# A change to a kernel

A Trainium2 kernel in raw Bass. Each change is traced through the code before it is run; then its result is given, and at the end why.

## The inputs

The reference program's inputs, by name, type and shape:

~~~text
dense_ctx: float32 [2048, 16]
ids: int32 [2048, 40]
tbl_0: float32 [1000, 32]
tbl_1: float32 [1250, 32]
tbl_2: float32 [1000, 32]
tbl_3: float32 [12500, 32]
tbl_4: float32 [1000, 32]
tbl_5: float32 [125000, 32]
tbl_6: float32 [12500, 32]
tbl_7: float32 [1000, 32]
tbl_8: float32 [1000, 32]
tbl_9: float32 [12500, 32]
tbl_10: float32 [12500, 32]
tbl_11: float32 [1000, 32]
tbl_12: float32 [125000, 32]
tbl_13: float32 [1000, 32]
tbl_14: float32 [125000, 32]
tbl_15: float32 [1250, 32]
tbl_16: float32 [125000, 32]
tbl_17: float32 [1250, 32]
tbl_18: float32 [1000, 32]
tbl_19: float32 [1250, 32]
tbl_20: float32 [1000, 32]
tbl_21: float32 [125000, 32]
tbl_22: float32 [125000, 32]
tbl_23: float32 [1000, 32]
tbl_24: float32 [12500, 32]
tbl_25: float32 [125000, 32]
tbl_26: float32 [1000, 32]
tbl_27: float32 [12500, 32]
tbl_28: float32 [1250, 32]
tbl_29: float32 [12500, 32]
tbl_30: float32 [1250, 32]
tbl_31: float32 [1000, 32]
tbl_32: float32 [1000, 32]
tbl_33: float32 [1000, 32]
tbl_34: float32 [1000, 32]
tbl_35: float32 [1250, 32]
tbl_36: float32 [1000, 32]
tbl_37: float32 [1250, 32]
tbl_38: float32 [1000, 32]
tbl_39: float32 [1250, 32]
W_top1: float32 [796, 512]
b_top1: float32 [512]
W_top2: float32 [512, 256]
b_top2: float32 [256]
W_top3: float32 [256, 1]
L0_rec_W: float32 [780, 32, 32]
~~~

## The kernel

This version passes the check below.

~~~python
from contextlib import ExitStack
import numpy as np
import concourse.bass as bass
from concourse import mybir
F32 = mybir.dt.float32
BF16 = mybir.dt.bfloat16
I32 = mybir.dt.int32
I16 = mybir.dt.int16
ACT = mybir.ActivationFunctionType
ALU = mybir.AluOpType
PART = 128
BATCH, FIELDS, EMB, DENSE = 2048, 40, 32, 16
HID1, HID2 = 512, 256
CHUNK = 512
CHUNKS = BATCH // CHUNK
Q = PART // EMB
GROUPS = FIELDS // Q
GATHERS = CHUNK // EMB
PAIRS = FIELDS * (FIELDS - 1) // 2
PER_KT = EMB // Q
DENSE_ROW = Q * (PER_KT - 1)
M1, M2 = HID1 // PART, HID2 // PART
def plan_quads():
    def inside(g, rs):
        others = [q for q in range(Q) if q not in rs]
        return [(r, (g, g, tuple(sorted(rs[at + 1:] + others)))) for at, r in enumerate(rs)]
    def packed(a, b, c, d):
        a, b, c, d = inside(a, [0, 1, 2]), inside(b, [3, 0, 1]), inside(c, [2, 3, 0]), inside(d, [1, 2, 3])
        return [dict(a + b[:1]), dict(b[1:] + c[:2]), dict(c[2:] + d)]
    quads = []
    for g in range(1, GROUPS):
        quads += [{r: (g, c, tuple(range(Q))) for r in range(Q)} for c in range(g)]
        if g == 1:
            a, b = inside(0, [0, 1, 2]), inside(1, [2, 3, 0])
            quads += [dict(a[:2] + b[:2]), dict(a[2:] + b[2:])]
        elif (g - 1) % Q == 0:
            quads += packed(*range(g - Q + 1, g + 1))
    return quads
QUAD = plan_quads()
QUADS = len(QUAD)
TOTAL = CHUNKS * QUADS
KT = -(-QUADS // PER_KT)
assert QUADS % PER_KT < PER_KT and sum(len(qs) for quad in QUAD for _, _, qs in quad.values()) == PAIRS
def groups_of(n):
    return {g for entry in QUAD[n].values() for g in entry[:2]}
def first_quad(g):
    return next(n for n in range(QUADS) if g in groups_of(n))
def last_quad(g):
    return [n for n in range(QUADS) if g in groups_of(n)][-1]
def halves_of(n):
    halves = []
    for half in range(2):
        there = [(r, QUAD[n][r][1]) for r in (2 * half, 2 * half + 1) if r in QUAD[n]]
        if len(there) == 2 and there[0][1] == there[1][1]:
            halves.append([(there[0][1], there[0][0], there[1][0])])
        else:
            halves.append([(c, r, r) for r, c in there])
    assert all(halves)
    return halves
ROW_SLOTS, ET_SLOTS, PROD_SLOTS = 6, 13, 3
PAIR_BANKS = 3
TRANSPOSE_AHEAD = 1
LOADS = [(0, 3), (3, 10), (10, 21), (21, 36), (36, QUADS)]
LAYERS = [(KT, M1), (M1, M2), (M2, 1)]
MLP_OUTS = M1 + M2 + 1
MLP_STEPS = [(layer_, m_, k_) for layer_, (ins_, outs_) in enumerate(LAYERS)
             for m_ in range(outs_) for k_ in range(ins_)]
def mlp_out(layer, m):
    return sum(outs for _, outs in LAYERS[:layer]) + m
HOT_ROWS = 1000
HOT_FIELDS = [0, 2, 4, 7, 8, 11, 13, 18, 20, 23, 26, 31, 32, 33, 34, 36]
PERM = HOT_FIELDS + [f for f in range(FIELDS) if f not in HOT_FIELDS]
HOT_GROUPS = len(HOT_FIELDS) // Q
HOT_COUNT = (4, 3, 2, 2)
HOTS = [(t, g) for t in range(CHUNKS) for g in range(HOT_COUNT[t])]
GATHERED = [(t, g) for t in range(CHUNKS) for g in range(HOT_COUNT[t], GROUPS)]
UNITS, PARTS_OF = 8, 3
HOT_SLOTS = 4
SPLITS = [(g, part) for g in range(HOT_GROUPS) for part in range(PARTS_OF - 1)]
def batches(steps):
    tiles = {}
    for step in steps:
        tiles.setdefault(step[1:4], []).append(step)
    cut = []
    for tile in tiles.values():
        starts = list(range(0, len(tile) - 1, 2))
        cut += [tile[a:b] for a, b in zip(starts, starts[1:] + [len(tile)])]
    return cut
def plan_sides():
    sides = {at: [] for at in range(TOTAL)}
    for h, at in ((2, 0), (3, 2)):
        for u in range(UNITS):
            sides[at + u // HOT_SLOTS].append(("hot", h, u))
    own = HOT_COUNT[0]
    units = [("hot", h, u) for h in range(own, own + HOT_COUNT[1]) for u in range(UNITS)]
    for k, unit in enumerate(units):
        sides[6 + k * (QUADS - 7) // len(units)].append(unit)
    for t in range(1, CHUNKS):
        steps = batches([("mlp", t - 1) + step for step in MLP_STEPS])
        hots = [h for h, (t_, _) in enumerate(HOTS) if t_ == t + 1]
        cycles = [at for at in range(0, TOTAL, 2) if t * QUADS <= at < (t + 1) * QUADS]
        first = 3 * M1
        blocks = steps[:first] + [(h, u) for h in hots[:1] for u in range(0, UNITS, 2)]
        blocks += steps[first:] + [(h, u) for h in hots[1:] for u in range(0, UNITS, 2)]
        for k, block in enumerate(blocks):
            at = cycles[k if hots else k * len(cycles) // len(blocks)]
            if isinstance(block, tuple):
                h, u = block
                sides[at].append(("hot", h, u))
                sides[at + 1].append(("hot", h, u + 1))
            else:
                sides[at] += block
    return sides
SIDES = plan_sides()
MADE_AHEAD = (2, 4, 4, 4)
MAKES = {at: [] for at in range(TOTAL)}
MAKES[0] = [(2, u) for u in range(HOT_SLOTS, UNITS)]
for unit in range(UNITS):
    MAKES[1 + unit // HOT_SLOTS].append((3, unit))
for side_at, items in SIDES.items():
    for item in items:
        if item[0] == "hot" and item[1] >= HOT_COUNT[0]:
            MAKES[side_at - MADE_AHEAD[side_at // QUADS]].append(item[1:])
def steps_of(at):
    steps = [item for item in SIDES[at] if item[0] == "mlp"]
    return steps, int(len(steps) > 0 and at % QUADS % PER_KT == 0)
def use_of(item):
    return ("hot", item[1]) if item[0] == "hot" else ("mlp", item[1], mlp_out(item[2], item[3]))
USES = list(dict.fromkeys([("hot", 0), ("hot", 1)] + [use_of(item) for at in SIDES for item in SIDES[at]]))
USE_BEFORE = dict(zip(USES[1:], USES))
FIRST_MADE = {unit[0]: at for at, made in MAKES.items() for unit in made if unit[1] == 0}
SHORTENED_AT = {max(at // 2 * 2 - 4, 4): h for h, at in FIRST_MADE.items() if h >= HOT_COUNT[0]}
assert len(SHORTENED_AT) == len(HOTS) - HOT_COUNT[0]
def wait(engine, semaphore, count):
    if count > 0:
        engine.wait_ge(semaphore, count)
def hots_until(t, g):
    return sum(h <= (t, g) for h in HOTS)
def gathered_until(t, g):
    return sum(h <= (t, g) for h in GATHERED)
def first_of_sum(kt, r):
    return next(n for n in range(kt * PER_KT, QUADS) if r in QUAD[n])
def last_of_sum(kt, r):
    return [n for n in range(kt * PER_KT, min((kt + 1) * PER_KT, QUADS)) if r in QUAD[n]][-1]
def build(nc, ids, bases, table, hot_ids, hot_table, dense, wt, w1, b1, w2, b2, w3, out):
    ctx = ExitStack()
    with ctx:
        def sb(name, shape, dt=F32):
            return ctx.enter_context(nc.sbuf_tensor(name, shape, dt))
        def sem(name):
            return ctx.enter_context(nc.semaphore(name))
        weights = sb("weights", [PART, QUADS, PART])
        rows = sb("rows", [PART, ROW_SLOTS, CHUNK])
        eT = sb("eT", [PART, ET_SLOTS, CHUNK])
        prods = sb("prods", [PART, PROD_SLOTS, Q, CHUNK])
        zs = sb("zs", [PART, 2, KT, CHUNK])
        h1s = sb("h1s", [PART, M1, CHUNK])
        h2s = sb("h2s", [PART, M2, CHUNK])
        y_s = sb("y_s", [PART, CHUNK // Q])
        w1s = sb("w1s", [PART, KT, HID1])
        w2s = sb("w2s", [PART, M1, HID2])
        w3s = sb("w3s", [PART, M2])
        b1s = sb("b1s", [PART, M1])
        b2s = sb("b2s", [PART, M2])
        idx = sb("idx", [PART, GROUPS, CHUNKS, GATHERS], I32)
        base = sb("base", [PART, GROUPS], I32)
        dense_s = sb("dense_s", [DENSE, CHUNK])
        ids32 = sb("ids32", [PART, Q, CHUNK], I32)
        ids16 = sb("ids16", [PART, 2, Q, CHUNK], I16)
        code = sb("code", [PART, UNITS], I32)
        hot = sb("hot", [PART, HOT_SLOTS, Q, CHUNK], BF16)
        parts = sb("parts", [PART, HOT_GROUPS - 1, PARTS_OF, Q * UNITS * EMB], BF16)
        select = sb("select", [PART, EMB + DENSE_ROW])
        place = sb("place", [DENSE, Q, EMB])
        tps = ctx.enter_context(nc.psum_tensor("tps", [PART, PAIR_BANKS, 2, CHUNK], F32))
        zps = ctx.enter_context(nc.psum_tensor("zps", [PART, CHUNK], F32))
        mlp_ps = ctx.enter_context(nc.psum_tensor("mlp_ps", [PART, CHUNK], F32))
        spare = zs[:, :, :, :].rearrange("p a k c -> p (a k c)")
        group_cols = Q * UNITS * EMB
        ids_cols = slice((HOT_GROUPS - 1) * group_cols, (HOT_GROUPS - 1) * group_cols + Q * CHUNK)
        raw_parts = [spare[:, g * group_cols:(g + 1) * group_cols] for g in range(HOT_GROUPS - 1)]
        raw_parts.append(spare[:, ids_cols.stop:ids_cols.stop + group_cols])
        spare_ids = spare[:, ids_cols].bitcast(I32)
        wide_ids = [spare_ids if h == 1 else ids32[:, :, :].rearrange("p q c -> p (q c)") for h in range(len(HOTS))]
        part_of = [[parts[:, g, part, :] for part in range(PARTS_OF)] for g in range(HOT_GROUPS - 1)]
        part_of.append([w1s[:, part, :].bitcast(BF16) for part in range(PARTS_OF)])
        between_banks = [mlp_ps[:, :]] * MLP_OUTS
        last_banks = [mlp_ps[:, :]] + [tps[:, at // 2, at % 2, :] for at in range(MLP_OUTS - 1)]
        ids_loaded = sem("ids_loaded")
        ids_based = sem("ids_based")
        rows_gathered = [sem(f"rows_gathered{s}") for s in range(ROW_SLOTS)]
        w_loaded = [sem(f"w_loaded{s}") for s in range(len(LOADS))]
        hot_ids_loaded = [sem(f"hot_ids_loaded{s}") for s in range(2)]
        hot_table_loaded = [sem(f"hot_table_loaded{g}") for g in range(HOT_GROUPS)]
        ids_short = sem("ids_short")
        rounded = sem("rounded")
        remainder = sem("remainder")
        hot_made = sem("hot_made")
        hot_used = sem("hot_used")
        hot_drained = sem("hot_drained")
        code_built = sem("code_built")
        consts_built = sem("consts_built")
        place_built = sem("place_built")
        mlp_loaded = sem("mlp_loaded")
        dense_loaded = sem("dense_loaded")
        transposed = sem("transposed")
        t_filled = sem("t_filled")
        multiplied = sem("multiplied")
        reduced = sem("reduced")
        z_drained = sem("z_drained")
        mlp_filled = sem("mlp_filled")
        mlp_drained = sem("mlp_drained")
        y_stored = sem("y_stored")
        gather_order = list(dict.fromkeys(g for _, g in GATHERED))
        def based_at(g):
            return gather_order.index(g) + 1
        def slot_free(engine, k):
            if k >= ET_SLOTS:
                t, g = divmod(k - ET_SLOTS, GROUPS)
                engine.wait_ge(multiplied, 2 * (t * QUADS + last_quad(g) + 1))
        def groups_there(engine, t, n):
            for g in sorted(groups_of(n)):
                if first_quad(g) == n and g < HOT_COUNT[t]:
                    engine.wait_ge(hot_drained, hots_until(t, g))
                elif first_quad(g) == n:
                    engine.wait_ge(transposed, gathered_until(t, g))
        block = ctx.enter_context(nc.Block())
        @block.sync
        def _(sp):
            def load_ids(h):
                t, g = HOTS[h]
                src = hot_ids[g, t].partition_broadcast(PART)
                sp.dma_start(wide_ids[h], src).then_inc(hot_ids_loaded[h % 2], 16)
            def load_dense(t):
                wait(sp, reduced, (t - 1) * QUADS + PER_KT * (KT - 1) + 1)
                sp.dma_start(dense_s[:, :], dense[:, t * CHUNK:(t + 1) * CHUNK]).then_inc(dense_loaded, 16)
            def load_weights(a, b):
                for (from_, to), loaded in list(zip(LOADS, w_loaded))[a:b]:
                    sp.dma_start(weights[:, from_:to, :], wt[:, from_:to, :]).then_inc(loaded, 16)
            def load_table(g):
                sp.dma_start(raw_parts[g], hot_table[:, g]).then_inc(hot_table_loaded[g], 16)
            sp.dma_start(idx[:], ids).then_inc(ids_loaded, 16)
            sp.dma_start(base[:], bases).then_inc(ids_loaded, 16)
            load_table(0)
            load_ids(0)
            load_table(1)
            load_ids(1)
            load_weights(0, 1)
            load_table(2)
            sp.wait_ge(ids_short, 1)
            sp.wait_ge(hot_made, 2)
            load_ids(2)
            load_table(3)
            sp.wait_ge(ids_short, 3)
            load_ids(3)
            load_weights(1, len(LOADS))
            for t in range(CHUNKS):
                for h in range(HOT_COUNT[0], len(HOTS)):
                    if HOTS[h][0] - 1 == t:
                        sp.wait_ge(ids_short, h)
                        load_ids(h)
                load_dense(t)
        @block.gpsimd
        def _(pool):
            pool.iota(code[:, :], pattern=[[1, UNITS]], base=0, channel_multiplier=UNITS).then_inc(code_built, 1)
            pool.memset(place[:, :, :], 0.0).then_inc(place_built, 1)
            pool.wait_ge(place_built, 1)
            pool.affine_select(out=place[:, :, DENSE_ROW:], in_=place[:, :, DENSE_ROW:], compare_op=ALU.not_equal,
                               fill=1.0, base=0, pattern=[[-Q, Q], [-1, Q]],
                               channel_multiplier=1).then_inc(place_built, 1)
            for k, (t, g) in enumerate(GATHERED):
                wait(pool, ids_based, based_at(g))
                wait(pool, transposed, k - ROW_SLOTS + 1)
                for m in range(GATHERS):
                    pool.indirect_dma_start(
                        rows[:, k % ROW_SLOTS, m * EMB:(m + 1) * EMB], None, table,
                        bass.IndirectOffsetOnAxis(ap=idx[:, g, t, m:m + 1], axis=0),
                    ).then_inc(rows_gathered[k % ROW_SLOTS], 16)
        @block.scalar
        def _(act):
            def split_at(g, part):
                return SPLITS.index((g, part)) + 1
            def drain_z(t, kt):
                if t == 0 and kt == 0:
                    act.wait_ge(remainder, len(SPLITS))
                act.wait_ge(reduced, t * QUADS + min((kt + 1) * PER_KT, QUADS))
                act.activation(zs[:, t % 2, kt, :], zps[:, :], ACT.Copy).then_inc(z_drained, 1)
            def drain_mlp(t, banks, layer, m):
                out_tile = mlp_out(layer, m)
                act.wait_ge(mlp_filled, t * MLP_OUTS + out_tile + 1)
                if layer < 2:
                    dst, bias = [(h1s, b1s), (h2s, b2s)][layer]
                    act.activation(dst[:, m, :], banks[out_tile], ACT.Relu,
                                   bias=bias[:, m:m + 1]).then_inc(mlp_drained, 1)
                else:
                    wait(act, y_stored, t * 16)
                    act.activation(y_s[:, :], banks[out_tile][:, 0:CHUNK // Q],
                                   ACT.Copy).then_inc(mlp_drained, 1)
                    act.wait_ge(mlp_drained, t * MLP_OUTS + MLP_OUTS)
                    act.dma_start(out[0:1, t * CHUNK:(t + 1) * CHUNK].rearrange("o (q b) -> (o q) b", q=Q),
                                  y_s[0:PART:EMB, :]).then_inc(y_stored, 16)
            def shorten(h):
                act.wait_ge(hot_ids_loaded[h % 2], 16 * (h // 2 + 1))
                wait(act, hot_made, (h - 1) * UNITS)
                act.activation(ids16[:, h % 2].rearrange("p q c -> p (q c)"), wide_ids[h],
                               ACT.Copy).then_inc(ids_short, 1)
            def round_part(g, part):
                if part == 0:
                    act.wait_ge(hot_table_loaded[g], 16)
                else:
                    act.wait_ge(remainder, split_at(g, part - 1))
                act.activation(part_of[g][part], raw_parts[g], ACT.Copy).then_inc(rounded, 1)
            def drain_hot(h):
                t, g = HOTS[h]
                act.wait_ge(hot_used, (h + 1) * UNITS)
                slot_free(act, t * GROUPS + g)
                act.activation(eT[:, (t * GROUPS + g) % ET_SLOTS, :], mlp_ps[:, :], ACT.Copy).then_inc(hot_drained, 1)
            def drain_sums(at):
                if at >= 0 and (at % QUADS == QUADS - 1 or at % QUADS % PER_KT == PER_KT - 1):
                    drain_z(at // QUADS, at % QUADS // PER_KT)
            def drain_tiles(steps):
                for _, t, layer, m, k in steps:
                    if k == LAYERS[layer][0] - 1:
                        drain_mlp(t, between_banks, layer, m)
            round_part(0, 0)
            round_part(0, 1)
            shorten(0)
            round_part(1, 0)
            shorten(1)
            round_part(1, 1)
            round_part(2, 0)
            drain_hot(0)
            shorten(2)
            drain_hot(1)
            round_part(2, 1)
            round_part(3, 0)
            round_part(3, 1)
            shorten(3)
            for at in range(0, TOTAL, 2):
                if at in SHORTENED_AT:
                    shorten(SHORTENED_AT[at])
                if at == QUADS // 2 * 2:
                    act.wait_ge(mlp_loaded, 16 * 5)
                steps, between = steps_of(at)
                if not between:
                    drain_tiles(steps)
                drain_sums(at - 1)
                if between:
                    drain_tiles(steps)
                drain_sums(at)
                for kind, *step in SIDES[at] + SIDES[at + 1]:
                    if kind == "hot" and step[1] == UNITS - 1:
                        drain_hot(step[0])
                        if step[0] == HOT_COUNT[0] - 1:
                            for dst, src in ((w1s, w1), (w2s, w2), (w3s, w3), (b1s, b1), (b2s, b2)):
                                act.dma_start(dst[:], src).then_inc(mlp_loaded, 16)
            drain_z(CHUNKS - 1, KT - 1)
            for layer, (_, outs) in enumerate(LAYERS):
                for m in range(outs):
                    drain_mlp(CHUNKS - 1, last_banks, layer, m)
            act.wait_ge(y_stored, 16 * CHUNKS)
        @block.vector
        def _(dve):
            def rest(g, part):
                dve.wait_ge(rounded, SPLITS.index((g, part)) + 1)
                if part == 1:
                    dve.wait_ge(remainder, SPLITS.index((g, 0)) + 1)
                dst = raw_parts[g] if part == 0 else part_of[g][2]
                dve.tensor_tensor(dst, raw_parts[g], part_of[g][part], ALU.subtract).then_inc(remainder, 1)
            def make_unit(h, u):
                short = h > 0 or u >= 2
                if h == 0 and u == 0:
                    dve.wait_ge(hot_ids_loaded[0], 16)
                    dve.wait_ge(code_built, 1)
                elif u == (2 if h == 0 else 0):
                    dve.wait_ge(ids_short, h + 1)
                wait(dve, hot_used, h * UNITS + u - HOT_SLOTS + 1)
                dve.tensor_scalar(hot[:, (h * UNITS + u) % HOT_SLOTS], ids16[:, h % 2] if short else ids32[:, :, :],
                                  code[:, u:u + 1], None, ALU.is_equal).then_inc(hot_made, 1)
            def transpose(k):
                t, g = GATHERED[k]
                dve.wait_ge(rows_gathered[k % ROW_SLOTS], (k // ROW_SLOTS + 1) * (16 * GATHERS))
                slot_free(dve, t * GROUPS + g)
                dve.transpose(eT[:, (t * GROUPS + g) % ET_SLOTS, :], rows[:, k % ROW_SLOTS, :]).then_inc(transposed, 1)
            dve.wait_ge(ids_loaded, 32)
            for g in gather_order:
                group = idx[:, g].rearrange("p t m -> p (t m)")
                dve.tensor_tensor(group, group, base[:, g:g + 1].to_broadcast([PART, CHUNKS * GATHERS]),
                                  ALU.add).then_inc(ids_based, 1)
            dve.memset(select[:, :], 0.0).then_inc(consts_built, 1)
            dve.wait_ge(consts_built, 1)
            for q in range(Q):
                dve.memset(select[EMB * q:EMB * (q + 1), DENSE_ROW + q:DENSE_ROW + q + 1],
                           1.0).then_inc(consts_built, 1)
            rest(0, 0)
            for u in range(2):
                make_unit(0, u)
            rest(0, 1)
            for u in range(2, UNITS):
                make_unit(0, u)
                if u == 4:
                    rest(1, 0)
            rest(1, 1)
            for u in range(UNITS):
                make_unit(1, u)
            rest(2, 0)
            for u in range(HOT_SLOTS):
                make_unit(2, u)
            rest(2, 1)
            rest(3, 0)
            done = 0
            for at in range(TOTAL):
                t, n = divmod(at, QUADS)
                ahead = min(at + TRANSPOSE_AHEAD, TOTAL - 1)
                ahead = (ahead // QUADS, max(max(groups_of(n)) for n in range(ahead % QUADS + 1)))
                while done < len(GATHERED) and GATHERED[done] <= ahead:
                    transpose(done)
                    done += 1
                groups_there(dve, t, n)
                for half, banks in enumerate(halves_of(n)):
                    pair = (2 * at + half) % PAIR_BANKS
                    dve.wait_ge(t_filled, 2 * at + half + 1)
                    for c, r, to in banks:
                        last = dve.tensor_tensor(prods[:, at % PROD_SLOTS, r:to + 1, :],
                                                 tps[:, pair, r % 2:to % 2 + 1, :],
                                                 eT[:, (t * GROUPS + c) % ET_SLOTS, :].unsqueeze(1).to_broadcast(
                                                     [PART, to - r + 1, CHUNK]),
                                                 ALU.mult)
                    last.then_inc(multiplied, 1)
                for unit in MAKES[at]:
                    make_unit(*unit)
                if at == 0:
                    rest(3, 1)
        @block.tensor
        def _(pe):
            def transform(at):
                t, n = divmod(at, QUADS)
                if t == 0 and n in [a for a, _ in LOADS]:
                    pe.wait_ge(w_loaded[[a for a, _ in LOADS].index(n)], 16)
                groups_there(pe, t, n)
                wait(pe, multiplied, 2 * at - 1)
                for half in range(2):
                    for r in (2 * half, 2 * half + 1):
                        if r in QUAD[n]:
                            part = slice(EMB * r, EMB * (r + 1))
                            slot = (t * GROUPS + QUAD[n][r][0]) % ET_SLOTS
                            last = pe.matmul(tps[:, (2 * at + half) % PAIR_BANKS, r % 2, :], weights[part, n, :],
                                             eT[part, slot, :], start=True, stop=True)
                    last.then_inc(t_filled, 1)
            def add_dense(t):
                pe.wait_ge(dense_loaded, 16 * (t + 1))
                if t == 0:
                    pe.wait_ge(place_built, 2)
                for r in range(Q):
                    pe.matmul(zps[EMB * r:EMB * (r + 1), :], place[:, r, :],
                              dense_s[:, :], start=True, stop=False)
            def reduce(at):
                t, n = divmod(at, QUADS)
                kt, slot = divmod(n, PER_KT)
                if slot == 0:
                    wait(pe, z_drained, t * KT + kt)
                    if kt == KT - 1:
                        add_dense(t)
                pe.wait_ge(multiplied, 2 * at + 2)
                for r in sorted(QUAD[n]):
                    off = DENSE_ROW - Q * slot
                    last = pe.matmul(zps[EMB * r:EMB * (r + 1), :], select[:, off:off + EMB],
                                     prods[:, at % PROD_SLOTS, r, :],
                                     start=kt < KT - 1 and n == first_of_sum(kt, r), stop=n == last_of_sum(kt, r))
                last.then_inc(reduced, 1)
            def bank_free(use):
                kind, *before = USE_BEFORE[use]
                if kind == "hot":
                    pe.wait_ge(hot_drained, before[0] + 1)
                else:
                    pe.wait_ge(mlp_drained, before[0] * MLP_OUTS + before[1] + 1)
            def look_up(h, u):
                t, g = HOTS[h]
                at = h * UNITS + u
                if u == 0 and h > 0:
                    bank_free(("hot", h))
                pe.wait_ge(hot_made, at + 1)
                for part in range(PARTS_OF):
                    if t == 0 and u == 0:
                        if part < 2:
                            pe.wait_ge(rounded, SPLITS.index((g, part)) + 1)
                        else:
                            pe.wait_ge(remainder, SPLITS.index((g, 1)) + 1)
                    for q in range(Q):
                        col = (q * UNITS + u) * EMB
                        last = pe.matmul(mlp_ps[EMB * q:EMB * (q + 1), :], part_of[g][part][:, col:col + EMB],
                                         hot[:, at % HOT_SLOTS, q, :], start=u == 0 and part == 0,
                                         stop=u == UNITS - 1 and part == PARTS_OF - 1)
                last.then_inc(hot_used, 1)
            def look_ups(at):
                for kind, *step in SIDES[at]:
                    if kind == "hot":
                        look_up(*step)
            def mlp(t, banks, layer, m, k):
                out_tile = mlp_out(layer, m)
                if k == 0 and banks is between_banks:
                    bank_free(("mlp", t, out_tile))
                if m == 0 and layer > 0:
                    pe.wait_ge(mlp_drained, t * MLP_OUTS + mlp_out(layer - 1, k) + 1)
                if layer == 0 and m == 0:
                    pe.wait_ge(z_drained, t * KT + k + 1)
                end = k == LAYERS[layer][0] - 1
                if layer < 2:
                    last = pe.matmul(banks[out_tile], [w1s, w2s][layer][:, k, m * PART:(m + 1) * PART],
                                     [zs[:, t % 2, k, :], h1s[:, k % M1, :]][layer], start=k == 0, stop=end)
                else:
                    for q in range(Q):
                        last = pe.matmul(banks[out_tile][EMB * q:EMB * q + 1, 0:CHUNK // Q], w3s[:, k:k + 1],
                                         h2s[:, k, q * CHUNK // Q:(q + 1) * CHUNK // Q], start=k == 0, stop=end)
                if end:
                    last.then_inc(mlp_filled, 1)
            for h in range(2):
                for u in range(UNITS):
                    look_up(h, u)
            pe.wait_ge(consts_built, 1 + Q)
            for at in range(0, TOTAL, 2):
                steps, between = steps_of(at)
                if at == QUADS // 2 * 2:
                    pe.wait_ge(mlp_loaded, 16 * 5)
                transform(at)
                for _, t, layer, m, k in steps[:len(steps) - between]:
                    mlp(t, between_banks, layer, m, k)
                if not steps and at > 0:
                    reduce(at - 1)
                look_ups(at)
                transform(at + 1)
                if steps:
                    reduce(at - 1)
                for _, t, layer, m, k in steps[len(steps) - between:]:
                    mlp(t, between_banks, layer, m, k)
                reduce(at)
                look_ups(at + 1)
            reduce(TOTAL - 1)
            wait(pe, mlp_drained, (CHUNKS - 1) * MLP_OUTS)
            for layer, (ins, outs) in enumerate(LAYERS):
                for k in range(ins):
                    for m in range(outs):
                        mlp(CHUNKS - 1, last_banks, layer, m, k)
def kernel(**inputs):
    import concourse.bacc as bacc
    from concourse.bass_utils import run_bass_kernel_spmd
    x = {name: np.asarray(a) for name, a in inputs.items()}
    ids = x["ids"][:, PERM].reshape(CHUNKS, GATHERS, EMB, GROUPS, Q).transpose(4, 2, 3, 0, 1)
    ids = ids.reshape(PART, GROUPS, CHUNKS, GATHERS)
    tables = [x[f"tbl_{f}"] for f in range(FIELDS)]
    first = np.cumsum([0] + [len(a) for a in tables[:-1]], dtype=np.int32)
    bases = np.repeat(first[PERM].reshape(GROUPS, Q).T, EMB, axis=0)
    hot_ids = x["ids"][:, HOT_FIELDS].reshape(CHUNKS, CHUNK, HOT_GROUPS, Q).transpose(2, 0, 3, 1)
    hot_table = np.zeros((HOT_GROUPS, Q, PART * UNITS, EMB), tables[0].dtype)
    for at, f in enumerate(HOT_FIELDS):
        hot_table[at // Q, at % Q, :HOT_ROWS] = tables[f]
    hot_table = hot_table.reshape(HOT_GROUPS, Q, PART, UNITS * EMB).transpose(2, 0, 1, 3)
    number = {}
    for a in range(FIELDS):
        for b in range(a + 1, FIELDS):
            number[a, b] = len(number)
    w = x["L0_rec_W"]
    wt = np.zeros((Q, EMB, QUADS, Q, EMB), w.dtype)
    w1 = np.zeros((KT, PART, HID1), x["W_top1"].dtype)
    for n in range(QUADS):
        for r, (g, c, qs) in QUAD[n].items():
            for q in qs:
                a, b = PERM[c * Q + q], PERM[g * Q + r]
                k = number[min(a, b), max(a, b)]
                wt[r, :, n, q, :] = w[k].T if a < b else w[k]
                w1[n // PER_KT, EMB * r + Q * (n % PER_KT) + q] = x["W_top1"][k]
    for d in range(DENSE):
        w1[KT - 1, EMB * (d // Q) + DENSE_ROW + d % Q] = x["W_top1"][PAIRS + d]
    arrays = {
        "ids": ids,
        "bases": bases,
        "table": np.concatenate(tables),
        "hot_ids": hot_ids.reshape(HOT_GROUPS, CHUNKS, Q * CHUNK),
        "hot_table": hot_table.reshape(PART, HOT_GROUPS, Q * UNITS * EMB),
        "dense": x["dense_ctx"].T,
        "wt": wt.reshape(PART, QUADS, PART),
        "w1": w1.transpose(1, 0, 2),
        "b1": x["b_top1"].reshape(M1, PART).T,
        "w2": x["W_top2"].reshape(M1, PART, HID2).transpose(1, 0, 2),
        "b2": x["b_top2"].reshape(M2, PART).T,
        "w3": x["W_top3"].reshape(M2, PART).T,
    }
    arrays = {f"in_{name}": np.ascontiguousarray(a) for name, a in arrays.items()}
    nc = bacc.Bacc("TRN2", target_bir_lowering=False, num_devices=1)
    aps = {name: nc.dram_tensor(name, a.shape, mybir.dt.from_np(a.dtype), kind="ExternalInput").ap()
           for name, a in arrays.items()}
    out = nc.dram_tensor("out_y", (BATCH, 1), F32, kind="ExternalOutput").ap()
    build(nc, aps["in_ids"], aps["in_bases"], aps["in_table"], aps["in_hot_ids"],
          aps["in_hot_table"], aps["in_dense"], aps["in_wt"],
          aps["in_w1"], aps["in_b1"], aps["in_w2"], aps["in_b2"], aps["in_w3"], out.rearrange("b o -> o b"))
    r = run_bass_kernel_spmd(nc, [arrays], core_ids=[0])
    return r.results[0]["out_y"]
~~~

## The check

Each version is built for the chip and then run in the instruction-level simulator with its race detector on. The run must end, and the outputs must be finite and agree with the reference within bounds. A version can fail by a data race, a semaphore race, a deadlock, NaN or inf, wrong values, a read of memory that it has not written, or a refusal by the build. The simulator fills memory that was never written with NaN and refuses most reads of bytes that still belong to an earlier tile.

## Change 1, to the kernel above

~~~diff
--- before.py
+++ after.py
@@ -71,8 +71,8 @@
 HOT_FIELDS = [0, 2, 4, 7, 8, 11, 13, 18, 20, 23, 26, 31, 32, 33, 34, 36]
 PERM = HOT_FIELDS + [f for f in range(FIELDS) if f not in HOT_FIELDS]
 HOT_GROUPS = len(HOT_FIELDS) // Q
-HOT_COUNT = (4, 3, 2, 2)
-HOTS = [(t, g) for t in range(CHUNKS) for g in range(HOT_COUNT[t])]
+HOT_COUNT = (4, 4, 2, 2)
+HOTS = [(t, g) for t in range(CHUNKS) for g in ((3, 0, 1, 2) if t == 1 else range(HOT_COUNT[t]))]
 GATHERED = [(t, g) for t in range(CHUNKS) for g in range(HOT_COUNT[t], GROUPS)]
 UNITS, PARTS_OF = 8, 3
 HOT_SLOTS = 4
@@ -86,6 +86,7 @@
         starts = list(range(0, len(tile) - 1, 2))
         cut += [tile[a:b] for a, b in zip(starts, starts[1:] + [len(tile)])]
     return cut
+CYCLES = [at for t in range(CHUNKS) for at in [(t * QUADS,)] + [(t * QUADS + n, t * QUADS + n + 1) for n in range(1, QUADS, 2)]]
 def plan_sides():
     sides = {at: [] for at in range(TOTAL)}
     for h, at in ((2, 0), (3, 2)):
@@ -98,21 +99,28 @@
     for t in range(1, CHUNKS):
         steps = batches([("mlp", t - 1) + step for step in MLP_STEPS])
         hots = [h for h, (t_, _) in enumerate(HOTS) if t_ == t + 1]
-        cycles = [at for at in range(0, TOTAL, 2) if t * QUADS <= at < (t + 1) * QUADS]
+        twos = [cycle[0] for cycle in CYCLES if len(cycle) == 2 and cycle[0] // QUADS == t]
         first = 3 * M1
         blocks = steps[:first] + [(h, u) for h in hots[:1] for u in range(0, UNITS, 2)]
         blocks += steps[first:] + [(h, u) for h in hots[1:] for u in range(0, UNITS, 2)]
-        for k, block in enumerate(blocks):
-            at = cycles[k if hots else k * len(cycles) // len(blocks)]
+        for at, block in zip(twos, blocks):
             if isinstance(block, tuple):
                 h, u = block
                 sides[at].append(("hot", h, u))
                 sides[at + 1].append(("hot", h, u + 1))
             else:
                 sides[at] += block
+    for k, n in enumerate(EARLY_AT):
+        sides[(CHUNKS - 1) * QUADS + n].append(("mlp", CHUNKS - 1, 0, 0, k))
     return sides
+EARLY_AT = (37, 39, 41, 43, 45, 51)
 SIDES = plan_sides()
-MADE_AHEAD = (2, 4, 4, 4)
+EARLY = [("mlp", CHUNKS - 1, 0, 0, k) for k in range(len(EARLY_AT))]
+def by_scalar(h, u):
+    return HOTS[h][0] == 1 and u not in (1, 4, 7) or HOTS[h][0] > 1 and u % 2 == 1
+def made_until(h, u, scalar):
+    return sum(by_scalar(h_, u_) == scalar for h_ in range(len(HOTS)) for u_ in range(UNITS) if (h_, u_) <= (h, u))
+MADE_AHEAD = 4
 MAKES = {at: [] for at in range(TOTAL)}
 MAKES[0] = [(2, u) for u in range(HOT_SLOTS, UNITS)]
 for unit in range(UNITS):
@@ -120,22 +128,21 @@
 for side_at, items in SIDES.items():
     for item in items:
         if item[0] == "hot" and item[1] >= HOT_COUNT[0]:
-            MAKES[side_at - MADE_AHEAD[side_at // QUADS]].append(item[1:])
+            MAKES[max(side_at - MADE_AHEAD, min(side_at, 4))].append(item[1:])
 def steps_of(at):
-    steps = [item for item in SIDES[at] if item[0] == "mlp"]
-    return steps, int(len(steps) > 0 and at % QUADS % PER_KT == 0)
+    return [item for item in SIDES[at] if item[0] == "mlp"]
 def use_of(item):
     return ("hot", item[1]) if item[0] == "hot" else ("mlp", item[1], mlp_out(item[2], item[3]))
 USES = list(dict.fromkeys([("hot", 0), ("hot", 1)] + [use_of(item) for at in SIDES for item in SIDES[at]]))
 USE_BEFORE = dict(zip(USES[1:], USES))
 FIRST_MADE = {unit[0]: at for at, made in MAKES.items() for unit in made if unit[1] == 0}
-SHORTENED_AT = {max(at // 2 * 2 - 4, 4): h for h, at in FIRST_MADE.items() if h >= HOT_COUNT[0]}
-assert len(SHORTENED_AT) == len(HOTS) - HOT_COUNT[0]
+SHORTENED_AT = {max(at - (at % QUADS + 1) % 2 - 4, 3): h for h, at in FIRST_MADE.items() if h >= HOT_COUNT[0]}
+assert len(SHORTENED_AT) == len(HOTS) - HOT_COUNT[0] and set(SHORTENED_AT) <= {cycle[0] for cycle in CYCLES}
 def wait(engine, semaphore, count):
     if count > 0:
         engine.wait_ge(semaphore, count)
 def hots_until(t, g):
-    return sum(h <= (t, g) for h in HOTS)
+    return HOTS.index((t, g)) + 1
 def gathered_until(t, g):
     return sum(h <= (t, g) for h in GATHERED)
 def first_of_sum(kt, r):
@@ -168,6 +175,8 @@
         ids32 = sb("ids32", [PART, Q, CHUNK], I32)
         ids16 = sb("ids16", [PART, 2, Q, CHUNK], I16)
         code = sb("code", [PART, UNITS], I32)
+        minus_code = sb("minus_code", [PART, UNITS])
+        ones = sb("ones", [PART, 1])
         hot = sb("hot", [PART, HOT_SLOTS, Q, CHUNK], BF16)
         parts = sb("parts", [PART, HOT_GROUPS - 1, PARTS_OF, Q * UNITS * EMB], BF16)
         select = sb("select", [PART, EMB + DENSE_ROW])
@@ -195,7 +204,10 @@
         ids_short = sem("ids_short")
         rounded = sem("rounded")
         remainder = sem("remainder")
-        hot_made = sem("hot_made")
+        hot_made_dve = sem("hot_made_dve")
+        hot_made_act = sem("hot_made_act")
+        codes_turned = sem("codes_turned")
+        distances = sem("distances")
         hot_used = sem("hot_used")
         hot_drained = sem("hot_drained")
         code_built = sem("code_built")
@@ -248,7 +260,7 @@
             load_weights(0, 1)
             load_table(2)
             sp.wait_ge(ids_short, 1)
-            sp.wait_ge(hot_made, 2)
+            sp.wait_ge(hot_made_dve, 2)
             load_ids(2)
             load_table(3)
             sp.wait_ge(ids_short, 3)
@@ -301,7 +313,8 @@
                                   y_s[0:PART:EMB, :]).then_inc(y_stored, 16)
             def shorten(h):
                 act.wait_ge(hot_ids_loaded[h % 2], 16 * (h // 2 + 1))
-                wait(act, hot_made, (h - 1) * UNITS)
+                if h >= 2:
+                    act.wait_ge(hot_made_dve, made_until(h - 2, UNITS - 1, False))
                 act.activation(ids16[:, h % 2].rearrange("p q c -> p (q c)"), wide_ids[h],
                                ACT.Copy).then_inc(ids_short, 1)
             def round_part(g, part):
@@ -310,6 +323,13 @@
                 else:
                     act.wait_ge(remainder, split_at(g, part - 1))
                 act.activation(part_of[g][part], raw_parts[g], ACT.Copy).then_inc(rounded, 1)
+            def make_unit(h, u):
+                act.wait_ge(hot_used, h * UNITS + u - HOT_SLOTS + 1)
+                columns = hot[:, (h * UNITS + u) % HOT_SLOTS].rearrange("p q c -> p (q c)")
+                act.activation(columns, ids16[:, h % 2].rearrange("p q c -> p (q c)"), ACT.Abs,
+                               bias=minus_code[:, u:u + 1]).then_inc(distances, 1)
+                act.wait_ge(distances, made_until(h, u, True))
+                act.activation(columns, columns, ACT.Relu, scale=-1.0, bias=ones[:, 0:1]).then_inc(hot_made_act, 1)
             def drain_hot(h):
                 t, g = HOTS[h]
                 act.wait_ge(hot_used, (h + 1) * UNITS)
@@ -335,25 +355,30 @@
             round_part(2, 1)
             round_part(3, 0)
             round_part(3, 1)
+            act.wait_ge(code_built, 1)
+            act.activation(minus_code[:, :], code[:, :], ACT.Copy, scale=-1.0).then_inc(codes_turned, 1)
+            act.wait_ge(codes_turned, 1)
+            act.wait_ge(consts_built, 2 + Q)
             shorten(3)
-            for at in range(0, TOTAL, 2):
+            for cycle in CYCLES:
+                at = cycle[0]
                 if at in SHORTENED_AT:
                     shorten(SHORTENED_AT[at])
-                if at == QUADS // 2 * 2:
+                if at == QUADS:
                     act.wait_ge(mlp_loaded, 16 * 5)
-                steps, between = steps_of(at)
-                if not between:
-                    drain_tiles(steps)
+                drain_tiles(steps_of(at))
                 drain_sums(at - 1)
-                if between:
-                    drain_tiles(steps)
-                drain_sums(at)
-                for kind, *step in SIDES[at] + SIDES[at + 1]:
+                if len(cycle) == 2:
+                    drain_sums(at)
+                for kind, *step in [item for quad in cycle for item in SIDES[quad]]:
                     if kind == "hot" and step[1] == UNITS - 1:
                         drain_hot(step[0])
-                        if step[0] == HOT_COUNT[0] - 1:
+                        if HOTS[step[0]] == (1, HOT_GROUPS - 1):
                             for dst, src in ((w1s, w1), (w2s, w2), (w3s, w3), (b1s, b1), (b2s, b2)):
                                 act.dma_start(dst[:], src).then_inc(mlp_loaded, 16)
+                for unit in [unit for quad in cycle for unit in MAKES[quad]]:
+                    if by_scalar(*unit):
+                        make_unit(*unit)
             drain_z(CHUNKS - 1, KT - 1)
             for layer, (_, outs) in enumerate(LAYERS):
                 for m in range(outs):
@@ -372,11 +397,11 @@
                 if h == 0 and u == 0:
                     dve.wait_ge(hot_ids_loaded[0], 16)
                     dve.wait_ge(code_built, 1)
-                elif u == (2 if h == 0 else 0):
+                elif u == (2 if h == 0 else [by_scalar(h, u_) for u_ in range(UNITS)].index(False)):
                     dve.wait_ge(ids_short, h + 1)
                 wait(dve, hot_used, h * UNITS + u - HOT_SLOTS + 1)
                 dve.tensor_scalar(hot[:, (h * UNITS + u) % HOT_SLOTS], ids16[:, h % 2] if short else ids32[:, :, :],
-                                  code[:, u:u + 1], None, ALU.is_equal).then_inc(hot_made, 1)
+                                  code[:, u:u + 1], None, ALU.is_equal).then_inc(hot_made_dve, 1)
             def transpose(k):
                 t, g = GATHERED[k]
                 dve.wait_ge(rows_gathered[k % ROW_SLOTS], (k // ROW_SLOTS + 1) * (16 * GATHERS))
@@ -392,6 +417,7 @@
             for q in range(Q):
                 dve.memset(select[EMB * q:EMB * (q + 1), DENSE_ROW + q:DENSE_ROW + q + 1],
                            1.0).then_inc(consts_built, 1)
+            dve.memset(ones[:, :], 1.0).then_inc(consts_built, 1)
             rest(0, 0)
             for u in range(2):
                 make_unit(0, u)
@@ -428,7 +454,8 @@
                                                  ALU.mult)
                     last.then_inc(multiplied, 1)
                 for unit in MAKES[at]:
-                    make_unit(*unit)
+                    if not by_scalar(*unit):
+                        make_unit(*unit)
                 if at == 0:
                     rest(3, 1)
         @block.tensor
@@ -438,8 +465,8 @@
                 if t == 0 and n in [a for a, _ in LOADS]:
                     pe.wait_ge(w_loaded[[a for a, _ in LOADS].index(n)], 16)
                 groups_there(pe, t, n)
-                wait(pe, multiplied, 2 * at - 1)
                 for half in range(2):
+                    wait(pe, multiplied, 2 * at + half - PAIR_BANKS + 1)
                     for r in (2 * half, 2 * half + 1):
                         if r in QUAD[n]:
                             part = slice(EMB * r, EMB * (r + 1))
@@ -479,7 +506,10 @@
                 at = h * UNITS + u
                 if u == 0 and h > 0:
                     bank_free(("hot", h))
-                pe.wait_ge(hot_made, at + 1)
+                if by_scalar(h, u):
+                    pe.wait_ge(hot_made_act, made_until(h, u, True))
+                else:
+                    pe.wait_ge(hot_made_dve, made_until(h, u, False))
                 for part in range(PARTS_OF):
                     if t == 0 and u == 0:
                         if part < 2:
@@ -518,29 +548,32 @@
                 for u in range(UNITS):
                     look_up(h, u)
             pe.wait_ge(consts_built, 1 + Q)
-            for at in range(0, TOTAL, 2):
-                steps, between = steps_of(at)
-                if at == QUADS // 2 * 2:
+            for cycle in CYCLES:
+                at = cycle[0]
+                steps = steps_of(at)
+                if at == QUADS:
                     pe.wait_ge(mlp_loaded, 16 * 5)
+                together = len(steps) > 1
                 transform(at)
-                for _, t, layer, m, k in steps[:len(steps) - between]:
+                if not together and at > 0:
+                    reduce(at - 1)
+                for _, t, layer, m, k in steps:
                     mlp(t, between_banks, layer, m, k)
-                if not steps and at > 0:
+                look_ups(at)
+                if len(cycle) == 2:
+                    transform(at + 1)
+                if together:
                     reduce(at - 1)
-                look_ups(at)
-                transform(at + 1)
-                if steps:
-                    reduce(at - 1)
-                for _, t, layer, m, k in steps[len(steps) - between:]:
-                    mlp(t, between_banks, layer, m, k)
-                reduce(at)
-                look_ups(at + 1)
+                if len(cycle) == 2:
+                    reduce(at)
+                    look_ups(at + 1)
             reduce(TOTAL - 1)
             wait(pe, mlp_drained, (CHUNKS - 1) * MLP_OUTS)
             for layer, (ins, outs) in enumerate(LAYERS):
                 for k in range(ins):
                     for m in range(outs):
-                        mlp(CHUNKS - 1, last_banks, layer, m, k)
+                        if ("mlp", CHUNKS - 1, layer, m, k) not in EARLY:
+                            mlp(CHUNKS - 1, last_banks, layer, m, k)
 def kernel(**inputs):
     import concourse.bacc as bacc
     from concourse.bass_utils import run_bass_kernel_spmd
~~~

### Trace

1. Hunks in order.
- HOT_COUNT becomes (4, 4, 2, 2), and the chunk-1 entries of HOTS are ordered 3, 0, 1, 2.
- CYCLES is added; plan_sides takes pairs from it; EARLY_AT, EARLY, by_scalar, made_until and a single MADE_AHEAD are added; MAKES and SHORTENED_AT are re-formed; hots_until becomes an index.
- New SBUF tensors are minus_code [128, 8] F32 and ones [128, 1]. hot_made splits into hot_made_dve and hot_made_act; codes_turned and distances are added.
- Sync waits on hot_made_dve. Scalar's shorten changes its wait; scalar gains make_unit; the scalar loop runs over CYCLES, and the mlp loads start after (1, 3).
- Vector skips scalar units and sets ones. Tensor's transform waits per half, look_up picks a semaphore, the tensor loop runs over CYCLES, and EARLY steps leave the final loop over LAYERS.

2. Sizes. Quads for g = 1..9 sum to 45, with 2 extra at g = 1, 3 at g = 5 and 3 at g = 9. QUADS is 53, TOTAL 212, KT 7. Numbering: g=1 at 0, extras 1-2, g=2 at 3-4, g=3 at 5-7, g=4 at 8-11, g=5 at 12-16, packed 17-19, g=6 at 20-25, g=7 at 26-32, g=8 at 33-40, g=9 at 41-49, packed 50-52. CYCLES per chunk is one single quad plus 26 pairs starting at n = 1, 3, ..., 51.

3. HOTS by number: h0-3 are (0,0)..(0,3); h4 = (1,3), h5 = (1,0), h6 = (1,1), h7 = (1,2); h8, h9 are chunk 2; h10, h11 chunk 3. Do `h <= (t, g)` counts still mean completion order? `HOTS.index((t, g)) + 1` gives 5 for (1,3) and 6 for (1,0), matching the issue order of drain_hot. That closes.

4. Does the build's assertion hold? Units of h4..h7 lie at 6 + k*46//32. First units: h4 at 6, made at max(2, 4) = 4, shortened at max(4-1-4, 3) = 3. h5 (k=8) at 17, made at 13, shortened at 9. h6 (k=16) at 29, made at 25, shortened at 21. h7 (k=24) at 40, made at 36, shortened at 31. All are odd, hence cycle starts. In chunk 1, blocks are 12 + 4 + 5 + 4 = 25, within 26 pairs; h8 starts at n=25 (78), made at 74, shortened at 70 (n=17). h9 follows at 96, 92, 88 (n=35). The keys are distinct starts, and chunk 2 repeats them for h10 and h11. The assertion passes.

5. Space. The tensors total about 207,192 bytes per partition before the change, and 36 bytes are added, giving 207,228 against about 208 KiB. It fits.

6. New operands. `minus_code` is written by scalar from code after `code_built`, then `codes_turned` is waited on. `ones` comes from vector as the sixth consts_built increment, and scalar waits `2 + Q` = 6. Abs(id - code) followed by Relu(1 - d) gives 1 on a match and 0 for larger distances; the small integers matter only at 0 and 1, so BF16 rounding of a large distance does no harm. The `distances` wait orders the in-place second pass. ScalarE reads and writes SBUF, so the placement is legal.

7. First trips on scalar. Cycle (0,): nothing to drain. Cycle (1, 2): drain_hot(2) after h2's unit 7 in SIDES[1]. Cycle (3, 4): shorten(4), then drain_hot(3), because h3's units 4-7 are in SIDES[3]; then units made at 4: k = 0, 1, 2 lie at 6, 7, 8 and all map to 4; scalar takes u = 0 and 2. u = 0 waits hot_used >= 29, u = 2 waits 31; look_up(3, 7) at quad 3 brings hot_used to 32. These proceed.

8. Middle trip: the drain of h4. Its unit 7 is k = 7, at 6 + 322//32 = 16, so scalar's cycle (15, 16) calls drain_hot(4) with t, g = 1, 3. The lines are `slot_free(act, t * GROUPS + g)`, hence k = 13, and ET_SLOTS is still 13. `if k >= ET_SLOTS` is true; divmod(0, 10) gives chunk 0, group 0, so the wait is `multiplied >= 2 * (0 * QUADS + last_quad(0) + 1)`. Destination slot 13 % 13 = 0 does hold group 0 of chunk 0, so the wait is needed. Group 0 is the c of the first quad of every g, the last at n = 41. The count is 84.

9. Can `multiplied` reach 84 while scalar stands there? Before the wait, cycle (15, 16) has drained sums at 14 (none) and at 15 (kt = 1), so z_drained is 2. On the tensor queue, cycle (17, 18) runs transform(17), reduce(16), then look_ups(17). Unit k = 8 sits at 6 + 368//32 = 17 and is look_up(5, 0): `if u == 0 and h > 0: bank_free(("hot", h))`. USE_BEFORE of ("hot", 5) is ("hot", 4), so the tensor queue waits hot_drained >= 5.

10. hot_drained is 4 until drain_hot(4) ends. drain_hot(4) waits multiplied >= 84. Vector's multiply of quad 41 waits t_filled for quad 41, which comes from transform(41), behind look_up(5, 0) on the tensor queue. With quads up to 17 transformed, multiplied can reach at most 36. The cycle closes: scalar on vector, vector on tensor, tensor on scalar.

11. Does a different path release it? hot_drained is incremented only in drain_hot, and scalar's queue is strict FIFO in the Trainium skill's account of PSUM and engine queues, so no later instruction passes. Even without look_up(5, 0), reduce(24) needs z_drained >= 3 from scalar, before quad 41. In the earlier order, chunk 1 used k = 10, 11, 12, all below 13, and took no wait; the new fourth group is the one that wraps.

12. Remaining places, briefly. transform's `2 * at + half - PAIR_BANKS + 1` is 2*at - 2 for half 0 and 2*at - 1 for half 1. Half-index h uses bank pair h % 3, last used by h - 3, whose multiply raises the count to h - 2. The wait covers it.

13. shorten(h) for h >= 2 waits only vector's units of h - 2, while scalar's own units read the same ids16 half. For h4 that concerns h2, wholly vector-made. For h6, scalar's reads of h4 precede on scalar itself, and the look-ups that wait on their results come before later slot reuse. Any doubt here would arise at quad 21 or beyond, after the stop.

14. Weighing. The circular wait at quads 16-17 of chunk 0 is fixed by counts and occurs on every schedule; the steps before it show no race or illegal operand. The forecast is that the run stops with scalar in drain_hot(4), tensor in look_up(5, 0) and vector waiting for t_filled: a deadlock.

Verdict before the run: it deadlocks (chance of passing: 3 in 100).

### Result

The version failed with a data race.

~~~text
RaceCondition: Single-core race (core 0)
READ(ids16) without proper synchronization with prior op WRITE(ids16) which is Activation instruction #17, but this READ is only synchronized with Activation instructions through #16.
Prior Instruction I-1535 : ACT Activation wait:S[hot_made_dve]>=24 out=[dt.int16@ids16_set:[[4096, 128], [1, 2048]]] in=[dt.int32@ids32_set:[[2048, 128], [1, 2048]], 0, 1, 0] func=ActivationFunctionType.Copy  update:S[ids_short]++1
Current Instruction I-1539 : ACT Activation wait:S[hot_used]>=29 out=[dt.bfloat16@hot_set:[[8192, 128], [1, 2048]]] in=[dt.int16@ids16_set:[[4096, 128], [1, 2048]], dt.float32@minus_code_set:[[8, 128], [1, 1]], 1, 0] func=ActivationFunctionType.Abs  update:S[distances]++1
~~~

## Trying a fix

The prior instruction, `hot_made_dve>=24`, is `shorten(4)`, since 24 is `made_until(2, 7, False)`. It writes `ids16`. The current one, `hot_used>=29`, is scalar `make_unit(4, 0)`: 4 * 8 + 0 - 4 + 1 = 29. Its Abs reads that half, ordered only through Activation #16, the one before the write. The added `make_unit` has no `ids_short` wait; queue order on scalar does not supply it. The wait belongs there, covering every scalar unit; `h + 1` counts `shorten(h)`. The other new scalar read-backs already wait on `codes_turned` and `distances`. Behind this fault lies the deadlock of steps 8 to 10: k = 13 wraps at `ET_SLOTS` 13. A fourteenth slot gives (1, 3) a fresh place and keeps the new group order.

~~~diff
--- before.py
+++ after.py
@@ -58,5 +58,5 @@
     assert all(halves)
     return halves
-ROW_SLOTS, ET_SLOTS, PROD_SLOTS = 6, 13, 3
+ROW_SLOTS, ET_SLOTS, PROD_SLOTS = 6, 14, 3
 PAIR_BANKS = 3
 TRANSPOSE_AHEAD = 1
@@ -325,4 +325,5 @@
                 act.activation(part_of[g][part], raw_parts[g], ACT.Copy).then_inc(rounded, 1)
             def make_unit(h, u):
+                act.wait_ge(ids_short, h + 1)
                 act.wait_ge(hot_used, h * UNITS + u - HOT_SLOTS + 1)
                 columns = hot[:, (h * UNITS + u) % HOT_SLOTS].rearrange("p q c -> p (q c)")
~~~

Every scalar Abs now follows the completed `shorten(h)`, which is always issued earlier on scalar, so the wait cannot block forever. With 14 slots, k = 10 to 13 need no `slot_free` wait, and k = 14 is a vector transpose in chunk 1, after quad 41. One slot adds 2,048 bytes: 207,228 becomes 209,276, below about 208 KiB. In chunks 1 and 2 scalar waits for a look-up of its own cycle, whose inputs are made earlier. A further hidden ordering fault is the remaining risk. Chance of passing: 86 in 100.

The patched version passed the check.

The run confirms that both hunks together pass the check; neither was tested alone, and the patched version was not run on a chip. The wait cures the reported fault. Repeating it for each later scalar unit of one h adds no order; the first such unit, or the place just after `shorten` in the scalar loop, would do as well. The change stays whole, at the price of 2,048 bytes per partition.

## Why change 1 failed

In this checker, queue order on scalar is not completion: a read there is ordered after a write on its own engine only by an explicit drain or by a wait, direct or through another engine, on a semaphore that the write or a later compute instruction of that engine raises. Before the change only vector read `ids16`, behind `dve.wait_ge(ids_short, h + 1)`.

The second rule concerns slots: a drain must not wait for a use that cannot come until the drain itself has signalled. Before the change no drain of chunk 1 reached k = 13.

Chip harm is unclear. The Trainium skill's VectorE page measures stale same-engine reads, including a ScalarE accumulator output used as the next operation's scale. It also says one intervening DVE operation removed the staleness. Here one activation intervenes, that of `drain_hot(3)`, and the simulator's report does not settle whether a chip would read stale ids.

The trace in hindsight. Step 7 checked only `hot_used` for the scalar units and wrote "These proceed". It never asked who orders `ids16` for the read. Step 13 considered only the overwrite by a later `shorten`, and placed any doubt at quad 21 or beyond. Step 14 then stated that no race came earlier, and its forecast that the run would stop in the deadlock was wrong.

The printed code showed otherwise: vector's `make_unit` waits on `ids_short`, scalar's does not, and the same scalar function waits on `distances` between two activations of its own engine.

Step 13's overwrite does close, but through that `distances` wait, which completes the Abs read of `ids16`; "precede on scalar itself" is not enough.

The deadlock of steps 8 to 10 recounts correctly. No run showed it, since the race at cycle (3, 4) stopped the check first. In the patched version k = 13 skips `slot_free`'s wait, so the cycle is not there.

To carry over. When work moves to the engine that already produces its input, check that the old consumer's wait on that producer moves too, or that another wait already implies it; in this checker, order on the scalar queue does not stand in for the completion semaphore.
